# A change to a kernel

A Trainium2 kernel in Tile for eight cores. Each change is traced through the code before it is run; then its result is given, and at the end why.

## The inputs

From the reference program:

~~~python
kernel_name = 'mk_prb_d2_jaxref_r4_bbaa24'
~~~

The reference program's inputs, by name, type and shape, before any split over the cores:

~~~text
L0_attn_hidden_states: bfloat16 [16, 512, 256]
L0_attn_qkv_w: bfloat16 [768, 256]
L0_attn_q_norm_w: bfloat16 [256]
L0_attn_k_norm_w: bfloat16 [256]
L0_attn_lr_proj_w: bfloat16 [12, 256]
L0_attn_lr_proj_b: bfloat16 [12]
L0_attn_w0: bfloat16 [4, 128, 64]
L0_attn_w1: bfloat16 [4, 64, 128]
L0_attn_w2: bfloat16 [4, 128, 64]
L0_ffn_centroids: bfloat16 [16, 256]
L0_ffn_expert_biases: bfloat16 [16]
L0_ffn_Wr: bfloat16 [16, 256, 256]
L0_ffn_br: bfloat16 [16, 256]
L0_ffn_Ws: bfloat16 [2, 256, 256]
L0_ffn_bs: bfloat16 [2, 256]
L1_attn_gamma: bfloat16 [256]
L1_attn_w_qkv: bfloat16 [256, 3072]
L1_attn_w_out: bfloat16 [1024, 256]
L1_ffn_weight: bfloat16 [256, 256]
L1_ffn_alpha: bfloat16 [1]
L1_ffn_bias: bfloat16 [256]
~~~

## The kernel

This version passes the check below.

~~~python
import concourse.bass as bass
import concourse.tile as tile
from concourse import mybir
from concourse.masks import make_identity
FP32 = mybir.dt.float32
F16 = mybir.dt.float16
BF16 = mybir.dt.bfloat16
ACT = mybir.ActivationFunctionType
ALU = mybir.AluOpType
AX = mybir.AxisListType
NB = 2
S = 512
D = 256
NT = S // 128
NE = 16
NH = 16
NP = NH // 2
def input_shard_spec():
    return {"L0_attn_hidden_states": (("core_a", "core_b", "hbm"), None, None)}
def kernel(tc, ins, outs):
    nc = tc.nc
    with nc.allow_low_precision(reason="fp16 activations"), nc.allow_non_contiguous_dma(reason="small weights"):
        _body(tc, nc, ins, outs)
def _body(tc, nc, ins, outs):
    V, G, A, T = nc.vector, nc.gpsimd, nc.scalar, nc.tensor
    x_in = ins["L0_attn_hidden_states"]
    out = outs[0]
    from contextlib import ExitStack
    with ExitStack() as es:
        wp = es.enter_context(tc.sbuf_pool(name="weights", bufs=1))
        sb = es.enter_context(tc.sbuf_pool(name="work", bufs=1))
        ps = es.enter_context(tc.psum_pool(name="psum", bufs=1))
        dr = es.enter_context(tc.tile_pool(name="dram", bufs=2, space=bass.MemoryType.DRAM))
        def bank(tag, shape=(128, 512), dt=FP32):
            n = {"s": 4, "sm": 2, "acc": 2}[tag]
            return ps.tile(list(shape), dt, name="ps_" + tag, tag=tag, bufs=n)
        def small():
            return bank("sm")
        def small16():
            return bank("sm", (128, 1024), F16)
        xs = []
        for b in range(NB):
            xt = sb.tile([128, NT, D], BF16, name=f"xin{b}")
            nc.scalar.dma_start(out=xt[:], in_=x_in[b].rearrange("(t p) d -> p t d", p=128))
            xs.append(xt)
        def bcast(ap, n):
            return ap[:].rearrange("(o n) -> o n", o=1).to_broadcast([128, n])
        ebias = wp.tile([128, NE], BF16, name="ebias")
        nc.gpsimd.dma_start(out=ebias[:], in_=bcast(ins["L0_ffn_expert_biases"], NE))
        qnw = wp.tile([128, D], BF16, name="qnw")
        nc.gpsimd.dma_start(out=qnw[:], in_=bcast(ins["L0_attn_q_norm_w"], D))
        alpha = wp.tile([128, 1], BF16, name="alpha")
        nc.gpsimd.dma_start(out=alpha[:], in_=bcast(ins["L1_ffn_alpha"], 1))
        gam = wp.tile([128, 2], BF16, name="gam")
        nc.gpsimd.dma_start(out=gam[:], in_=ins["L1_attn_gamma"].rearrange("(k p) -> p k", p=128))
        brp = wp.tile([128, D], BF16, name="brp")
        V.memset(brp[:], 0.0)
        nc.gpsimd.dma_start(out=brp[0:16, :], in_=ins["L0_ffn_br"][:, :])
        nc.gpsimd.dma_start(out=brp[16:18, :], in_=ins["L0_ffn_bs"][:, :])
        fbias = wp.tile([1, D], BF16, name="fbias")
        nc.gpsimd.dma_start(out=fbias[:], in_=ins["L1_ffn_bias"][:].rearrange("(o n) -> o n", o=1))
        cT = wp.tile([128, 2, NE], BF16, name="cT")
        nc.sync.dma_start_transpose(out=cT[:], in_=ins["L0_ffn_centroids"][:, :])
        wqT = wp.tile([128, 2, D], BF16, name="wqT")
        nc.sync.dma_start_transpose(out=wqT[:], in_=ins["L0_attn_qkv_w"][0:D, :])
        w02 = wp.tile([128, 2, 4, 64], BF16, name="w02")
        nc.scalar.dma_start(out=w02[:, 0], in_=ins["L0_attn_w0"].rearrange("h c d -> c h d"))
        nc.scalar.dma_start(out=w02[:, 1], in_=ins["L0_attn_w2"].rearrange("h c d -> c h d"))
        w1T = wp.tile([128, 1, 256], BF16, name="w1T")
        nc.sync.dma_start_transpose(out=w1T[:], in_=ins["L0_attn_w1"].rearrange("h o k -> (h o) k"))
        wsT = wp.tile([128, 2, 2 * D], BF16, name="wsT")
        nc.sync.dma_start_transpose(out=wsT[:], in_=ins["L0_ffn_Ws"].rearrange("e o d -> (e o) d"))
        wr_rows = ins["L0_ffn_Wr"].rearrange("e o d -> (e o) d")
        wrT = []
        for c in range(2):
            w = sb.tile([128, 2, 8 * D], BF16, name=f"wrT{c}", tag="wrT", bufs=2)
            for j in range(2):
                nc.sync.dma_start_transpose(out=w[:, :, j * 1024:(j + 1) * 1024],
                                            in_=wr_rows[c * 2048 + j * 1024:c * 2048 + (j + 1) * 1024, :])
            wrT.append(w)
        identf = wp.tile([128, 128], F16, name="identf")
        make_identity(nc, identf[:])
        identb = wp.tile([128, 128], BF16, name="identb")
        V.tensor_copy(identb[:], identf[:])
        ones_r = wp.tile([1, 128], BF16, name="ones_r")
        V.memset(ones_r[:], 1.0)
        gz = [wp.tile([128, NT, 128], F16, name=f"gz{b}") for b in range(NB)]
        for b in range(NB):
            G.memset(gz[b][:], 0.0)
            G.memset(gz[b][:, :, 16:18], 0.5)
        epst = wp.tile([128, 2], FP32, name="epst")
        V.memset(epst[:, 0:1], 1e-5)
        V.memset(epst[:, 1:2], 1e-6)
        half = wp.tile([128, 2], FP32, name="half")
        V.memset(half[:, 0:1], 0.5)
        V.memset(half[:, 1:2], -0.5)
        ws = wp.tile([128, 2, D], F16, name="ws")
        wqs = wp.tile([128, 2, D], F16, name="wqs")
        w02T = wp.tile([128, 2, 2, 128], BF16, name="w02T")
        def setup0():
            V.tensor_tensor(out=wqs[:], in0=wqT[:], in1=qnw[:].unsqueeze(1).to_broadcast([128, 2, D]), op=ALU.mult)
            pst = bank("sm", (128, 2, 2, 128), BF16)
            for w in range(2):
                for p in range(2):
                    T.transpose(pst[:, w, p, :], w02[:, w, 2 * p:2 * p + 2, :].rearrange("p h d -> p (h d)"),
                                identb[:])
            A.activation(w02T[:], pst[:], ACT.Copy)
            wsum = sb.tile([128, 2, D], FP32, name="wsum", tag="sq", bufs=1)
            G.tensor_tensor(out=wsum[:], in0=wsT[:, :, 0:D], in1=wsT[:, :, D:2 * D], op=ALU.add)
            G.tensor_scalar(ws[:], wsum[:], 0.5, 0.0, op0=ALU.mult, op1=ALU.add)
        wqkv = wp.tile([128, 2, 3 * 1024], F16, name="wqkv")
        wo = wp.tile([128, 8, D], BF16, name="wo")
        wff = wp.tile([128, 2, D], BF16, name="wff")
        vaug = [wp.tile([128, NT, NH, 65], F16, name=f"vaug{b}") for b in range(NB)]
        def load1():
            raws = []
            for c in range(3):
                raw = sb.tile([128, 2, 1024], BF16, name="wraw", tag="pt", bufs=4)
                nc.sync.dma_start(out=raw[:], in_=ins["L1_attn_w_qkv"].rearrange("(k p) n -> p k n", p=128)
                                  [:, :, c * 1024:(c + 1) * 1024])
                raws.append(raw)
            return raws
        def load2():
            wfT = sb.tile([128, 2, D], BF16, name="wfT", tag="pt", bufs=4)
            nc.sync.dma_start_transpose(out=wfT[:], in_=ins["L1_ffn_weight"][:, :])
            nc.sync.dma_start(out=wo[:], in_=ins["L1_attn_w_out"].rearrange("(k p) n -> p k n", p=128))
            return wfT
        def setup1(raws, wfT):
            gam1 = wp.tile([128, 2, 2], FP32, name="gam1")
            G.tensor_scalar(gam1[:, 0, :], gam[:], 1.0, 1.0, op0=ALU.add, op1=ALU.mult)
            G.tensor_scalar(gam1[:, 1, :], gam[:], 1.0, 0.125, op0=ALU.add, op1=ALU.mult)
            yield
            for c in range(3):
                for k in range(2):
                    G.tensor_scalar(wqkv[:, k, c * 1024:(c + 1) * 1024], raws[c][:, k, :],
                                    gam1[:, 1 if c == 0 else 0, k:k + 1], 0.0, op0=ALU.mult, op1=ALU.add)
                    yield
            for b in range(NB):
                G.memset(vaug[b][:, :, :, 64:65], 1.0)
            ones_c = wp.tile([128, 128], FP32, name="ones_c")
            G.memset(ones_c[:], 1.0)
            alphaf = wp.tile([128, 1], FP32, name="alphaf")
            G.tensor_copy(alphaf[:], alpha[:])
            yield
            wabs = wp.tile([128, 1], FP32, name="wabs")
            wab = sb.tile([128, 2, D], BF16, name="wab", tag="tpn", bufs=2)
            A.activation(wab[:], wfT[:], ACT.Abs, accum_out=wabs[:])
            pd = small()
            T.matmul(pd[:, 0:1], lhsT=ones_c[:], rhs=wabs[:], start=True, stop=True)
            dl = wp.tile([128, 2], FP32, name="dl")
            V.tensor_scalar(dl[:, 0:1], pd[:, 0:1], 1.0 / (D * D), 0.7, op0=ALU.mult, op1=ALU.mult)
            V.tensor_scalar(dl[:, 1:2], dl[:, 0:1], -1.0, None, op0=ALU.mult)
            yield
            tp = sb.tile([128, 2, D], BF16, name="tp", tag="tpn", bufs=2)
            tn = sb.tile([128, 2, D], BF16, name="tn", tag="tpn", bufs=2)
            V.tensor_scalar(tp[:], wfT[:], dl[:, 0:1], alphaf[:], op0=ALU.is_gt, op1=ALU.mult)
            V.tensor_scalar(tn[:], wfT[:], dl[:, 1:2], alphaf[:], op0=ALU.is_lt, op1=ALU.mult)
            V.tensor_tensor(out=wff[:], in0=tp[:], in1=tn[:], op=ALU.subtract)
        def tr_pe(dst, src, eng):
            ptt = small16()
            v = ptt[:].rearrange("p (k s) -> p k s", k=2)
            for k in range(2):
                for t in range(NT):
                    T.transpose(v[:, k, t * 128:(t + 1) * 128], src[:, t, k * 128:(k + 1) * 128], identf[:])
            if eng is A:
                A.activation(dst[:], v, ACT.Copy)
            else:
                V.tensor_copy(dst[:], v)
        def tr_dma(dst, src):
            nc.sync.dma_start_transpose(out=dst[:], in_=src[:].rearrange("p t s -> p (t s)"))
        class St:
            pass
        sts = [St() for _ in range(NB)]
        def stat(name, shape):
            return sb.tile(list(shape), FP32, name=name, tag=name, bufs=2)
        def l0_ln(b):
            z, x = sts[b], xs[b]
            st = stat("st", (128, NT, 6))
            mv = stat("mv", (128, NT, 2))
            rstd = stat("rstd", (128, NT))
            for t in range(NT):
                V.bn_stats(st[:, t, :], x[:, t, :])
                V.bn_aggr(mv[:, t, :], st[:, t, :])
            A.activation(rstd[:], mv[:, :, 1], ACT.Sqrt, bias=epst[:, 0:1])
            V.reciprocal(rstd[:], rstd[:])
            yield
            xn = sb.tile([128, NT, D], F16, name="xn", tag="h2", bufs=4)
            for t in range(NT):
                V.tensor_scalar(xn[:, t, :], x[:, t, :], mv[:, t, 0:1], rstd[:, t:t + 1],
                                op0=ALU.subtract, op1=ALU.mult)
            r1 = stat("r1", (128, NT))
            nmr = stat("nmr", (128, NT))
            V.tensor_scalar(r1[:], rstd[:], 1.0, None, op0=ALU.add)
            V.scalar_tensor_tensor(nmr[:], mv[:, :, 0], -1.0, rstd[:], op0=ALU.mult, op1=ALU.mult)
            z.x1 = sb.tile([128, NT, D], FP32, name="x1", tag="x1", bufs=2)
            for t in range(NT):
                G.tensor_scalar(z.x1[:, t, :], x[:, t, :], r1[:, t:t + 1], nmr[:, t:t + 1],
                                op0=ALU.mult, op1=ALU.add)
            z.xnT = sb.tile([128, 2, S], F16, name="xnT", tag="xnT", bufs=2)
            tr_pe(z.xnT, xn, A if b else V)
            yield
        def l0_router(b):
            z = sts[b]
            xnT = z.xnT
            pr = small()
            prv = pr[:, 0:NT * NE].rearrange("p (t e) -> p t e", t=NT)
            for t in range(NT):
                for k in range(2):
                    T.matmul(prv[:, t, :], lhsT=xnT[:, k, t * 128:(t + 1) * 128], rhs=cT[:, k, :],
                             start=(k == 0), stop=(k == 1))
            def eb(ap):
                return ap[:].unsqueeze(2).to_broadcast([128, NT, NE])
            sh3 = (128, NT, NE)
            sc = stat("sc", sh3)
            V.tensor_tensor(out=sc[:], in0=prv, in1=ebias[:].unsqueeze(1).to_broadcast([128, NT, NE]), op=ALU.add)
            m1 = stat("m1", (128, NT))
            V.tensor_reduce(out=m1[:], in_=sc[:], axis=AX.X, op=ALU.max)
            sd = stat("sd", sh3)
            V.tensor_tensor(out=sd[:], in0=sc[:], in1=eb(m1), op=ALU.subtract)
            ex = stat("ex", sh3)
            A.activation(ex[:], sd[:], ACT.Exp)
            s2 = stat("s2", sh3)
            V.tensor_scalar(s2[:], sd[:], 0.0, -1e30, op0=ALU.is_ge, op1=ALU.mult)
            V.tensor_tensor(out=s2[:], in0=s2[:], in1=sd[:], op=ALU.add)
            m2 = stat("m2", (128, NT))
            V.tensor_reduce(out=m2[:], in_=s2[:], axis=AX.X, op=ALU.max)
            mask = stat("mask", sh3)
            V.tensor_tensor(out=mask[:], in0=sd[:], in1=eb(m2), op=ALU.is_ge)
            sm = stat("smx", (128, NT))
            V.tensor_reduce(out=sm[:], in_=ex[:], axis=AX.X, op=ALU.add)
            V.reciprocal(sm[:], sm[:])
            V.tensor_tensor(out=ex[:], in0=ex[:], in1=mask[:], op=ALU.mult)
            V.tensor_tensor(out=gz[b][:, :, 0:NE], in0=ex[:], in1=eb(sm), op=ALU.mult)
            yield
            pg = small16()
            for t in range(NT):
                T.transpose(pg[:, t * 128:(t + 1) * 128], gz[b][:, t, :], identf[:])
            z.gT = sb.tile([128, S], F16, name="gT", tag="gT", bufs=2)
            A.activation(z.gT[:], pg[:, 0:S], ACT.Copy)
            gd = dr.tile([NE, S], F16, name="gd", tag="gd")
            nc.sync.dma_start(out=gd[:], in_=z.gT[0:NE, :])
            z.gbs = [None] if b == 0 else []
            for c in range(len(z.gbs), 4):
                gb = sb.tile([128, 4, S], F16, name="gb", tag="gb", bufs=4)
                src = gd[c * 4:(c + 1) * 4, :].rearrange("e s -> (e s)").rearrange("(o n) -> o n", o=1)
                nc.sync.dma_start(out=gb[:].rearrange("p e s -> p (e s)"), in_=src.to_broadcast([128, 4 * S]))
                z.gbs.append(gb)
            yield
        def l0_q(b):
            z = sts[b]
            xnT = z.xnT
            ss = stat("ss", (128, NT))
            sh = stat("sh", (128, NT, 4))
            sqd = sb.tile([128, D], BF16, name="sqd", tag="sqd", bufs=2)
            qh = sb.tile([128, NT, D], F16, name="qh", tag="h2", bufs=4)
            sq = sb.tile([128, NT, D], FP32, name="sq", tag="sq", bufs=1)
            pws = []
            for a in range(2):
                t2 = slice(2 * a, 2 * a + 2)
                pq = bank("s")
                pw_ = bank("s")
                for dst, w in ((pq, wqT), (pw_, wqs)):
                    for c in range(2):
                        t = 2 * a + c
                        for k in range(2):
                            T.matmul(dst[:, c * D:(c + 1) * D], lhsT=xnT[:, k, t * 128:(t + 1) * 128],
                                     rhs=w[:, k, :], start=(k == 0), stop=(k == 1))
                for c in range(2):
                    A.activation(sqd[:], pq[:, c * D:(c + 1) * D], ACT.Square,
                                 accum_out=ss[:, 2 * a + c:2 * a + c + 1])
                A.activation(sq[:, t2], pw_[:].rearrange("p (c d) -> p c d", c=2), ACT.Square)
                V.tensor_reduce(out=sh[:, t2, :], in_=sq[:, t2].rearrange("p t (h d) -> p t h d", h=4),
                                axis=AX.X, op=ALU.add)
                pws.append(pw_)
                yield
            rms = stat("rms", (128, NT))
            A.activation(rms[:], ss[:], ACT.Sqrt, scale=1.0 / D, bias=epst[:, 1:2])
            shf = sh[:].rearrange("p t h -> p (t h)")
            A.activation(shf, shf, ACT.Sqrt)
            V.scalar_tensor_tensor(sh[:], rms[:].unsqueeze(2).to_broadcast([128, NT, 4]), 1e-5, sh[:],
                                   op0=ALU.mult, op1=ALU.add)
            V.reciprocal(sh[:], sh[:])
            for a in range(2):
                V.tensor_tensor(out=qh[:, 2 * a:2 * a + 2].rearrange("p t (h d) -> p (t h) d", h=4),
                                in0=pws[a][:].rearrange("p (g d) -> p g d", d=64),
                                in1=sh[:, 2 * a:2 * a + 2].rearrange("p t h -> p (t h)").unsqueeze(2)
                                .to_broadcast([128, 8, 64]), op=ALU.mult)
            yield
            qhT = sb.tile([128, 2, S], F16, name="qhT", tag="qhT", bufs=1)
            tr_pe(qhT, qh, A)
            yield
            z.hT = sb.tile([128, 4, S], F16, name="hT", tag="hT", bufs=2)
            for h in range(4):
                r = slice((h % 2) * 64, (h % 2) * 64 + 64)
                pab = []
                for w in range(2):
                    pw2 = bank("s")
                    T.matmul(pw2[:], lhsT=w02T[r, w, h // 2, :], rhs=qhT[r, h // 2, :], start=True, stop=True)
                    pab.append(pw2)
                sa = sb.tile([128, S], F16, name="sa", tag="sa", bufs=2)
                A.activation(sa[:], pab[0][:], ACT.Silu)
                V.tensor_tensor(out=z.hT[:, h, :], in0=sa[:], in1=pab[1][:], op=ALU.mult)
                yield
        def l0_moe(b):
            z = sts[b]
            accb = [bank("acc") for _ in range(2)]
            z.acc = [accb[t // 2][:, (t % 2) * D:(t % 2 + 1) * D] for t in range(NT)]
            acc = z.acc
            gus = {}
            def mkgu(c):
                gu = sb.tile([128, 4, 2, S], F16, name="gu", tag="gu", bufs=2)
                if z.gbs[c] is None:
                    pbs = []
                    for e in range(4):
                        pb = bank("s")
                        T.matmul(pb[:], lhsT=identf[:, c * 4 + e:c * 4 + e + 1].to_broadcast([128, 128]), rhs=z.gT[:],
                                 start=True, stop=True)
                        pbs.append(pb)
                    for e in range(4):
                        V.tensor_tensor(out=gu[:, e], in0=z.xnT[:],
                                        in1=pbs[e][:].unsqueeze(1).to_broadcast([128, 2, S]), op=ALU.mult)
                else:
                    for e in range(4):
                        eng = G if (b == 1 and e % 2 == 1) else V
                        eng.tensor_tensor(out=gu[:, e], in0=z.xnT[:],
                                          in1=z.gbs[c][:, e, :].unsqueeze(1).to_broadcast([128, 2, S]), op=ALU.mult)
                gus[c] = gu
            mkgu(0)
            yield
            if b == 0:
                for i in range(6):
                    T.matmul(acc[i % NT], lhsT=z.gT[:, 0:128], rhs=ws[:, i % 2, :], start=True, stop=True,
                             skip_group_check=True)
            for t in range(NT):
                ts = slice(t * 128, (t + 1) * 128)
                for k in range(2):
                    T.matmul(acc[t], lhsT=z.xnT[:, k, ts], rhs=ws[:, k, :], start=(k == 0 and t % 2 == 0), stop=False,
                             skip_group_check=True)
                T.matmul(acc[t], lhsT=z.gT[:, ts], rhs=brp[:], start=False, stop=False, skip_group_check=True)
            yield
            for c in range(4):
                if c + 1 < 4:
                    mkgu(c + 1)
                for t in range(NT):
                    ts = slice(t * 128, (t + 1) * 128)
                    for e in range(4):
                        for k in range(2):
                            ee = c * 4 + e
                            T.matmul(acc[t], lhsT=gus[c][:, e, k, ts],
                                     rhs=wrT[ee // 8][:, k, (ee % 8) * D:(ee % 8 + 1) * D],
                                     start=False, stop=False, skip_group_check=True)
                        if e % 2 == 1 and (c < 3 or e < 3):
                            yield
                    if c == 3:
                        for h in range(4):
                            T.matmul(acc[t][:, h * 64:(h + 1) * 64], lhsT=z.hT[:, h, ts],
                                     rhs=w1T[:, 0, h * 64:(h + 1) * 64], start=False, stop=(h == 3),
                                     skip_group_check=True)
                        yield
        def l0_post(b):
            z = sts[b]
            x1 = z.x1
            st2 = stat("st", (128, NT, 6))
            mv2 = stat("mv", (128, NT, 2))
            xh = sb.tile([128, NT, D], F16, name="xh", tag="h2", bufs=4)
            zr = sb.tile([128, NT, D], F16, name="zr", tag="h2", bufs=4)
            z.zT = sb.tile([128, 2, S], F16, name="zT", tag="zT", bufs=2)
            z.xhT = sb.tile([128, NT * 2, 128], F16, name="xhT", tag="xhT", bufs=2)
            for hf in range(2):
                t2 = slice(2 * hf, 2 * hf + 2)
                pv = stat("pv%d" % hf, (128, 2, 2))
                for t in (2 * hf, 2 * hf + 1):
                    V.tensor_tensor(out=x1[:, t, :], in0=z.acc[t], in1=x1[:, t, :], op=ALU.add)
                    V.bn_stats(st2[:, t, :], x1[:, t, :])
                    V.bn_aggr(mv2[:, t, :], st2[:, t, :])
                if b == 0:
                    A.activation(pv[:, 1, :], mv2[:, t2, 1], ACT.Sqrt, bias=epst[:, 0:1])
                    A.activation(pv[:, 0, :], mv2[:, t2, 1], ACT.Sqrt)
                    V.reciprocal(pv[:, 1, :], pv[:, 1, :])
                else:
                    V.tensor_copy(pv[:, 0, :], mv2[:, t2, 1])
                    V.tensor_scalar(pv[:, 1, :], mv2[:, t2, 1], 1e-5, None, op0=ALU.add)
                    G.tensor_tensor(out=pv[:], in0=pv[:], in1=half[:].unsqueeze(2).to_broadcast([128, 2, 2]),
                                    op=ALU.pow)
                yield
                rs2 = pv[:, 1, :]
                u2 = stat("u2%d" % hf, (128, 2))
                nm2 = stat("nm2%d" % hf, (128, 2))
                V.tensor_tensor(out=u2[:], in0=pv[:, 0, :], in1=rs2, op=ALU.mult)
                V.tensor_scalar(u2[:], u2[:], 1e-12 / 16.0, None, op0=ALU.max)
                V.reciprocal(u2[:], u2[:])
                V.tensor_tensor(out=u2[:], in0=u2[:], in1=rs2, op=ALU.mult)
                V.scalar_tensor_tensor(nm2[:], mv2[:, t2, 0], -1.0, rs2, op0=ALU.mult, op1=ALU.mult)
                for j in range(2):
                    t = 2 * hf + j
                    (G if b == 1 else V).tensor_scalar(zr[:, t, :], x1[:, t, :], mv2[:, t, 0:1], u2[:, j:j + 1],
                                                       op0=ALU.subtract, op1=ALU.mult)
                    G.tensor_scalar(xh[:, t, :], x1[:, t, :], pv[:, 1, j:j + 1], nm2[:, j:j + 1],
                                    op0=ALU.mult, op1=ALU.add)
                yield
                ptt = small16()
                v = ptt[:, 0:512].rearrange("p (k s) -> p k s", k=2)
                for k in range(2):
                    for j in range(2):
                        T.transpose(v[:, k, j * 128:(j + 1) * 128], zr[:, 2 * hf + j, k * 128:(k + 1) * 128], identf[:])
                yield
                V.tensor_copy(z.zT[:, :, hf * 256:(hf + 1) * 256], v)
            tr_dma(z.xhT, xh)
            yield
        def v_proj(b, t, c, tag, eng):
            zT = sts[b].zT
            pv = bank(tag)
            for k in range(2):
                T.matmul(pv[:], lhsT=zT[:, k, t * 128:(t + 1) * 128],
                         rhs=wqkv[:, k, 2048 + c * 512:2048 + (c + 1) * 512], start=(k == 0), stop=(k == 1))
            dst = vaug[b][:, t, c * 8:(c + 1) * 8, 0:64]
            src = pv[:].rearrange("p (h d) -> p h d", d=64)
            def fin():
                if eng is A:
                    A.activation(dst, src, ACT.Copy)
                else:
                    V.tensor_copy(dst, src)
            return eng, fin
        qks = {}
        pts = {}
        flags = {"acc_free": False}
        def qk_half(g, w, tag="sm"):
            b, p = divmod(g, NP)
            zT = sts[b].zT
            if w == 0:
                qks[g] = sb.tile([128, 2, S], F16, name="qk", tag="qk", bufs=3)
            qk = qks[g]
            pk = bank(tag)
            for k in range(2):
                T.matmul(pk[:], lhsT=wqkv[:, k, w * 1024 + p * 128:w * 1024 + (p + 1) * 128],
                         rhs=zT[:, k, :], start=(k == 0), stop=(k == 1))
            def fin():
                A.activation(qk[:, w, :], pk[:], ACT.Copy)
            return A, fin
        def attend(g, hh):
            b, p = divmod(g, NP)
            h = 2 * p + hh
            pt = pts.pop((g, hh))
            po = small()
            for _ in range(2 if g >= NP - LAG else 0):
                T.matmul(po[:, 260:512], lhsT=identf[:], rhs=wqkv[:, 0, 0:252], start=True, stop=True)
            pov = po[:, 0:NT * 65].rearrange("p (t d) -> p t d", t=NT)
            for it in range(NT):
                for jt in range(NT):
                    T.matmul(pov[:, it, :], lhsT=pt[:, it * NT + jt, :],
                             rhs=vaug[b][:, jt, h, :], start=(jt == 0), stop=(jt == NT - 1))
            ao = sts[b].ao
            def fin():
                rc = sb.tile([128, NT], FP32, name="rc", tag="rc", bufs=4)
                V.reciprocal(rc[:], pov[:, :, 64])
                V.tensor_tensor(out=ao[:, :, h * 64:(h + 1) * 64], in0=pov[:, :, 0:64],
                                in1=rc[:].unsqueeze(2).to_broadcast([128, NT, 64]), op=ALU.mult)
            return V, fin
        LAG = 2
        def layer1(g0, g1, side, side2):
            for g in range(g0, g1):
                if g < g1:
                    b, p = divmod(g, NP)
                    if p == 0:
                        sts[b].ao = sb.tile([128, NT, NH * 64], F16, name="ao", tag=("ao" if b == 0 else "gu"),
                                            bufs=(1 if b == 0 else 2))
                    qk = qks[g]
                    pe = [sb.tile([128, NT, S], F16, name="pe", tag="pe", bufs=4) for _ in range(2)]
                    nm = sb.tile([128, NT, 2], FP32, name="nm", tag="nm", bufs=4)
                for it in range(NT):
                    if g < g1:
                        p1 = [bank("s") for _ in range(2)]
                        for hh in range(2):
                            rr = slice(hh * 64, hh * 64 + 64)
                            T.matmul(p1[hh][:], lhsT=qk[rr, 0, it * 128:(it + 1) * 128], rhs=qk[rr, 1, :],
                                     start=True, stop=True)
                    fins = []
                    w = it - (2 if g + 1 == NP else 0)
                    if 0 <= w < 2 and g + 1 < g1:
                        fins.append(qk_half(g + 1, w))
                    if it >= 2 and g - LAG >= g0:
                        fins.append(attend(g - LAG, it - 2))
                    fins.extend(side(g, it))
                    if g < g1:
                        for hh in range(2):
                            V.tensor_reduce(out=nm[:, it, hh:hh + 1], in_=p1[hh][:], axis=AX.X, op=ALU.max,
                                            negate=True)
                        for hh in range(2):
                            A.activation(pe[hh][:, it, :], p1[hh][:], ACT.Exp, bias=nm[:, it, hh:hh + 1])
                            if hh == 0:
                                for e, f in fins:
                                    if e is A:
                                        f()
                    for e, f in fins:
                        if e is V or g >= g1:
                            f()
                    side2(g, it)
                    if g == g1 - 1:
                        if it == 0:
                            for hh in range(2):
                                pts[g, hh] = sb.tile([128, NT * NT, 128], F16, name="pt", tag="pt", bufs=4)
                        for hh in range(2 if it % 2 else 0):
                            nc.sync.dma_start_transpose(out=pts[g, hh][:, (it - 1) * NT:(it + 1) * NT, :],
                                                        in_=pe[hh][:, it - 1:it + 1, :].rearrange("p t s -> p (t s)"))
                if g < g1 - 1:
                    for hh in range(2):
                        pt = sb.tile([128, NT * NT, 128], F16, name="pt", tag="pt", bufs=4)
                        nc.sync.dma_start_transpose(out=pt[:], in_=pe[hh][:].rearrange("p t s -> p (t s)"))
                        pts[g, hh] = pt
        def project_out(b):
            z = sts[b]
            z.y = sb.tile([128, NT, D], BF16, name="y", tag="y", bufs=2)
            pf = [bank("acc") for _ in range(2)]
            pfs = [pf[t // 2][:, (t % 2) * D:(t % 2 + 1) * D] for t in range(NT)]
            for t in range(NT):
                T.matmul(pfs[t], lhsT=ones_r[:], rhs=fbias[:], start=(t % 2 == 0), stop=False, skip_group_check=True)
                for k in range(2):
                    T.matmul(pfs[t], lhsT=z.xhT[:, t * 2 + k, :], rhs=wff[:, k, :], start=False, stop=False,
                             skip_group_check=True)
            yield
            for p in range(NP):
                pa = small16()
                for t in range(NT):
                    T.transpose(pa[:, t * 128:(t + 1) * 128], z.ao[:, t, p * 128:(p + 1) * 128], identf[:])
                aoT = sb.tile([128, NT, 128], F16, name="aoT", tag="h2", bufs=4)
                A.activation(aoT[:], pa[:, 0:512].rearrange("p (c s) -> p c s", c=NT), ACT.Copy)
                yield
                for t in range(NT):
                    T.matmul(pfs[t], lhsT=aoT[:, t, :], rhs=wo[:, p, :], start=False, stop=(p == NP - 1),
                             skip_group_check=True)
                if p < NP - 1:
                    yield
            for t in range(NT):
                V.tensor_tensor(out=z.y[:, t, :], in0=pfs[t], in1=z.x1[:, t, :], op=ALU.add)
            yield
        def gather(b, hf):
            y = sts[b].y
            t2 = slice(2 * hf, 2 * hf + 2)
            every = sb.tile([128, 8, 2 * D], BF16, name="every", tag="wrT", bufs=2)
            with tc.collective(replica_groups=[list(range(8))], shared_outs=[every[:]], sems=1) as cc:
                (recv,) = cc.sems
                cc.remote_dma_broadcast_einops(every[:], y[:, t2].rearrange("p t d -> p (t d)"),
                                               remote_sem=recv, repeat="R p f -> S p R f")
                cc.wait_inc(recv, 16, acquire=[every[:]])
            ov = out.rearrange("(r b) (t p) d -> b p r t d", b=NB, p=128)
            for r in range(8):
                eng = nc.sync if r % 2 == 0 else nc.scalar
                eng.dma_start(out=ov[b][:, r, t2], in_=every[:, r, :].rearrange("p (t d) -> p t d", t=2))
        from itertools import chain
        def run(gen):
            for _ in gen:
                pass
        def weave2(ga, gb):
            live = [ga, gb]
            while live:
                for q in list(live):
                    try:
                        next(q)
                    except StopIteration:
                        live.remove(q)
                yield
        def weave(ga, gb):
            live = [ga, gb]
            while live:
                for q in list(live):
                    try:
                        next(q)
                    except StopIteration:
                        live.remove(q)
        EN = mybir.EngineType
        with tc.manual_schedule(engines={EN.Pool, EN.SP}):
            run(l0_ln(0))
            r0 = l0_router(0)
            next(r0)
            setup0()
            run(r0)
            raws = load1()
            su = setup1(raws, load2())
            weave(l0_moe(0), chain(l0_q(0), l0_ln(1), su, l0_router(1)))
            run(l0_post(0))
            run(l0_q(1))
        sidegen = chain(l0_moe(1), l0_post(1))
        def step(gen):
            try:
                next(gen)
                return True
            except StopIteration:
                return False
        proj = {}
        done = [0]
        def side(g, it):
            if g < 2:
                u = g * 4 + it
                return [v_proj(0, u // 2, u % 2, "sm", A if u % 2 else V)]
            if NP <= g < NP + 2:
                u = (g - NP) * 4 + it
                return [v_proj(1, u // 2, u % 2, "acc", A if u % 2 else V)]
            return []
        def side2(g, it):
            if 1 <= g < NP:
                n = 2 if (g < 6 and it != 1) else 1
                for _ in range(n):
                    step(sidegen)
                if g == NP - 1 and it == 1:
                    run(sidegen)
            elif NP + 2 <= g < NP + 6:
                if g == NP + 2 and it == 0:
                    proj[0] = project_out(0)
                    step(proj[0])
                step(proj[0])
            elif g >= NP + 6:
                if g == NP + 6 and it == 0:
                    run(proj[0])
                    proj[1] = project_out(1)
                    step(proj[1])
                step(proj[1])
        for e, f in [qk_half(0, 0, "s"), qk_half(0, 1, "s")]:
            f()
        with tc.manual_schedule(engines={EN.PE, EN.DVE, EN.Activation}):
            layer1(0, 2 * NP, side, side2)
        with tc.manual_schedule(engines={EN.PE, EN.DVE, EN.Activation}):
            last = 2 * NP - 1
            for g, hh, n in ((last - 1, 0, 1), (last - 1, 1, 5), (last, 0, 0), (last, 1, 0)):
                attend(g, hh)[1]()
                for _ in range(n):
                    step(proj[1])
            run(proj[1])
        for b in range(NB):
            for hf in range(2):
                gather(b, hf)
~~~

## The check

Each version is built for the chip and then run in the instruction-level simulator with its race detector on. The run must end, and the outputs must be finite and agree with the reference within bounds. A version can fail by a data race, a semaphore race, a deadlock, NaN or inf, wrong values, a read of memory that it has not written, or a refusal by the build. The simulator fills memory that was never written with NaN and refuses most reads of bytes that still belong to an earlier tile. Tile gives a tile its slot at its first write; tiles of one tag take their slots in the order in which the code first writes them, while other ready work may be reordered; a deadlock over slots is found when the kernel is built.

## Change 1, to the kernel above

~~~diff
--- before.py
+++ after.py
@@ -1,6 +1,7 @@
 import concourse.bass as bass
 import concourse.tile as tile
 from concourse import mybir
+from concourse.libnrt import PhysicalAddress, get_dma_mask_from_physical, logical_to_physical_core_id
 from concourse.masks import make_identity
 FP32 = mybir.dt.float32
 F16 = mybir.dt.float16
@@ -533,19 +534,35 @@
             for t in range(NT):
                 V.tensor_tensor(out=z.y[:, t, :], in0=pfs[t], in1=z.x1[:, t, :], op=ALU.add)
             yield
-        def gather(b, hf):
+        ov = out.rearrange("(r b) (t p) d -> b p r t d", b=NB, p=128)
+        def gather(b, n, tag):
             y = sts[b].y
-            t2 = slice(2 * hf, 2 * hf + 2)
-            every = sb.tile([128, 8, 2 * D], BF16, name="every", tag="wrT", bufs=2)
-            with tc.collective(replica_groups=[list(range(8))], shared_outs=[every[:]], sems=1) as cc:
-                (recv,) = cc.sems
-                cc.remote_dma_broadcast_einops(every[:], y[:, t2].rearrange("p t d -> p (t d)"),
-                                               remote_sem=recv, repeat="R p f -> S p R f")
-                cc.wait_inc(recv, 16, acquire=[every[:]])
-            ov = out.rearrange("(r b) (t p) d -> b p r t d", b=NB, p=128)
-            for r in range(8):
-                eng = nc.sync if r % 2 == 0 else nc.scalar
-                eng.dma_start(out=ov[b][:, r, t2], in_=every[:, r, :].rearrange("p (t d) -> p t d", t=2))
+            tn = NT // n
+            every = [sb.tile([128, 8, tn * D], BF16, name="every", tag=tag, bufs={"wrT": 2, "gb": 4}[tag])
+                     for _ in range(n)]
+            with tc.collective(replica_groups=[list(range(8))], shared_outs=[e[:] for e in every], sems=n,
+                               alternate_barrier_sems=True) as cc:
+                for arm in tc.SwitchCoreId([mybir.EngineType.Pool]):
+                    rank = arm.logical % 8
+                    phys = [logical_to_physical_core_id(arm.logical - rank + r, arm.node_id_4, trn_type="TRN2")
+                            for r in range(8)]
+                    if rank == 0:
+                        cc.wait_entry_barrier(synchronizes=[e[:] for e in every])
+                        for c in range(n):
+                            inc = sum(get_dma_mask_from_physical(phys[r], phys[0]).bit_count() for r in range(1, 8))
+                            cc.wait_inc(cc.sems[c], inc, acquire=[every[c][:]])
+                    else:
+                        root = PhysicalAddress.from_phys(phys[0], node_id=arm.node_id_4)
+                        for c in range(n):
+                            cc.remote_dma(every[c][:, rank, :],
+                                          y[:, c * tn:(c + 1) * tn].rearrange("p t d -> p (t d)"),
+                                          remote_sem=cc.sems[c], pid=root.pnc, routing_id=root.rid,
+                                          dma_engine_mask=get_dma_mask_from_physical(phys[rank], phys[0]))
+            def store(c, r, eng):
+                ts = slice(c * tn, (c + 1) * tn)
+                src = y[:, ts] if r == 0 else every[c][:, r, :].rearrange("p (t d) -> p t d", t=tn)
+                eng.dma_start(out=ov[b][:, r, ts], in_=src)
+            return store
         from itertools import chain
         def run(gen):
             for _ in gen:
@@ -587,7 +604,7 @@
             except StopIteration:
                 return False
         proj = {}
-        done = [0]
+        stores = []
         def side(g, it):
             if g < 2:
                 u = g * 4 + it
@@ -611,9 +628,15 @@
             elif g >= NP + 6:
                 if g == NP + 6 and it == 0:
                     run(proj[0])
+                    put0 = gather(0, 2, "wrT")
+                    stores.extend((put0, c, r) for c in range(2) for r in range(8))
                     proj[1] = project_out(1)
                     step(proj[1])
                 step(proj[1])
+                for _ in range(2):
+                    if it > 0 and stores:
+                        put0, c, r = stores.pop(0)
+                        put0(c, r, nc.sync)
         for e, f in [qk_half(0, 0, "s"), qk_half(0, 1, "s")]:
             f()
         with tc.manual_schedule(engines={EN.PE, EN.DVE, EN.Activation}):
@@ -625,6 +648,9 @@
                 for _ in range(n):
                     step(proj[1])
             run(proj[1])
-        for b in range(NB):
-            for hf in range(2):
-                gather(b, hf)
+        for put0, c, r in stores:
+            put0(c, r, nc.sync)
+        put = gather(1, NT, "gb")
+        for c in range(NT):
+            for r in range(8):
+                put(c, r, nc.sync if r % 2 == 0 else nc.scalar)
~~~

### Trace

1. The hunks, in order.
 - Import: `PhysicalAddress`, `get_dma_mask_from_physical`, `logical_to_physical_core_id`.
 - `gather`: `n` tiles `every` of tag `wrT` or `gb`, `n` semaphores, a per-core switch on Pool, peers sending into rank 0's tiles; it returns a function `store`.
 - `done` becomes the list `stores`.
 - `side2`: at g = NP+6, it = 0, `gather(0, 2, "wrT")` is issued inside layer 1, and 12 of the 16 stores are drained on SP.
 - Tail: leftover stores, then `gather(1, NT, "gb")` with stores on SP and Activation.

2. Shapes. `gather(0, 2, "wrT")` has tn = 2, so each tile is 8 * 512 * 2 = 8192 bytes per partition. A `wrT` tile is 2 * 2048 * 2 = 8192. Two tiles, two slots. `gather(1, 4, "gb")` has tn = 1, so 8 * 256 * 2 = 4096 bytes; `gb` is 4 * 512 * 2 = 4096. Four tiles, four slots. No pool grows.

3. Are the slots free? The last readers of `wrT` and `gb` are in `l0_moe(1)`. It is finished by `if g == NP - 1 and it == 1: run(sidegen)`, that is g = 7; the first gather is written at g = 14. Three `gb` tiles come from b = 0 (`z.gbs = [None]`) and four from b = 1, all read by `mkgu` in those generators. Each gather needs exactly its tag's slot count, and no later tile of either tag is written. No slot cycle arises.

4. Is y complete? `run(proj[0])` precedes `gather(0, ...)`. `project_out` yields 1 + 15 + 1 = 17 times; g = 10 to 13 gives 1 + 16 = 17 steps, with the final add into `z.y` before the last yield, so `run` only finishes the generator. `run(proj[1])` precedes the second gather. Tag `y` has two slots for two tiles. `y[:, c * tn:(c + 1) * tn]` covers 0:2 and 2:4, then 0:1 to 3:4. Each send reads written bytes.

5. Destinations. Sender `rank` writes `every[c][:, rank, :]` in core 0, width tn * D, matching the source. Seven senders name seven rows, so no two remote writes overlap. Row 0 is written by nobody. Does the root read it? `src = y[:, ts] if r == 0` takes the root's own result instead. On the root, rows 1 to 7 and y cover the output. `ov[b][:, r, ts]` has the old indexing with new slices, each element named once.

6. Semaphore counts. The old call waited for 16 with eight senders. The new wait is `sum(get_dma_mask_from_physical(phys[r], phys[0]).bit_count() for r in range(1, 8))`, and each sender passes the mask `get_dma_mask_from_physical(phys[rank], phys[0])`: the same function with the same source and destination. If each engine in the mask posts one increment, the root waits for exactly the full count. The Trainium skill's DMA page says each participating engine's last descriptor is an ordered +1, and that only the full count means all data landed. The remote call's own increments are not printed, but the construction agrees with that rule. Each chunk c has its own `cc.sems[c]`, so chunk 1's early increments cannot satisfy chunk 0's wait. That is the hazard the page warns of with a shared semaphore, and it is avoided.

7. Is the barrier reused unsafely? In the old broadcast every core waited for all cores, so none could run a collective ahead. Now a nonroot core sends and goes on, and could enter the second collective before the root has consumed the first barrier. `alternate_barrier_sems=True` is passed and there are exactly two collectives, so by its name the second takes the other semaphore set. The root, which sends nothing, calls `wait_entry_barrier` explicitly; the nonroot arms have sends, whose wait on the barrier lies inside the builder and is not printed. The printed lines show no two increments meeting one wait.

8. Ordering at the root. `acquire=[every[c][:]]` on the wait ties tile c to its arrival, and the stores read that tile afterwards. The dependency tracker orders the SP stores behind the Pool wait. Stores taken at it = 1, 2, 3 of g = 14 and 15 number 2 * 3 * 2 = 12; the remaining 4 go in the loop after `run(proj[1])`. `stores` is iterated there without popping, but nothing drains it later, so none is lost or repeated.

9. The loop rebinds the name `put0`: `put0, c, r = stores.pop(0)`. It becomes local to `side2`, and in the same function `put0 = gather(...)` assigns it too. The generator expression in `extend` closes over `put0`, but `extend` consumes it at once. No stale binding.

10. Transposes near remote writes. At g = 14 and 15 layer 1 still issues `dma_start_transpose` for `pt`. The skill's hang page says remote writes that close a cycle together with transposes in flight can hang the core. Tile serializes transposes against remote sends, which covers each sender. The data edges all lead to core 0, and the root's only outgoing traffic is barrier semaphores; data sends follow the barrier, so outgoing root writes of the same collective precede the arrivals. A second barrier write by the root comes at the tail of the code, after the transposes of `last` have completed. The first barrier's writes may neighbour transposes, but no data arrives before them. No cycle with data is seen.

11. Can the engines wait in a ring? Root SP stores wait for peers' sends; those sends need the peers' own `y`, earlier in their programs, and the root's barrier increment, which needs the old `wrT` uses to be over. Transposes queued behind root stores are delayed, not needed by any peer's first send. No wait leads back.

12. Pool legality. The sends move SBUF to SBUF, and no PSUM operand appears. The switch names only Pool, and the manual schedule names PE, DVE and Activation, so the Pool block lies outside the fixed order. The stores added in `side2` go to SP, also outside it.

13. Nonroot cores. `store` sits outside the switch, so cores 1 to 7 also copy `every[c][:, r, :]` for r = 1 to 7 to their `out`, though nobody wrote these bytes on those cores. Does that fail the check? The bytes hold old `wrT` or `gb` data, not never-written memory, so the fill alone gives no NaN. A refusal is possible if ownership is checked by actual writes on each core; a value failure is possible if every core's output is compared. `shared_outs=[e[:] for e in every]` declares the tiles as outputs of the collective on all cores, so the tile owns the slot by that declaration. Which cores' outputs are compared is not printed. This stays open and is the main risk.

14. Weighing. On the root every byte, count, slot and barrier closes. The riskiest new access is the store of rows 1 to 7; on the root `cc.wait_inc(cc.sems[c], inc, acquire=[every[c][:]])` closes it. On the other cores the read returns leftover data, and the verdict depends on whether their outputs or reads are judged. Nothing printed shows that they are, and the root-only design reads as consistent with core 0's output being the result. The forecast is a pass, with the read of unwritten rows on other cores as the leading alternative.

Verdict before the run: it passes the check (chance of passing: 60 in 100).

### Result

The version read memory that it had not written, or went out of bounds.

~~~text
concourse.bass_interp.WorkerFailure: Worker process crashed during simulation: 2 (exit code 1), 4 (exit code 1), 5 (exit code 1), 6 (exit code 1), 8 (exit code 1)
Worker 2 raised RuntimeError: Attempt to read data for sbuf tensor every_2413 (id: 270) accessed memory that's potentially conflicting with
- wrT0_134 (line 77, id: 19)
(The other workers' errors are in this exception's `raised`, and on stderr.)
~~~

## Why change 1 failed

Another version passed the same check. Against the failing version:

~~~diff
--- before.py
+++ after.py
@@ -535,11 +535,16 @@
                 V.tensor_tensor(out=z.y[:, t, :], in0=pfs[t], in1=z.x1[:, t, :], op=ALU.add)
             yield
         ov = out.rearrange("(r b) (t p) d -> b p r t d", b=NB, p=128)
-        def gather(b, n, tag):
+        def landing(n, tag):
+            every = [sb.tile([128, 8, NT // n * D], BF16, name="every", tag=tag, bufs={"wrT": 2, "gb": 4}[tag])
+                     for _ in range(n)]
+            for e in every:
+                G.memset(e[:, 1:8, :], 0.0)
+            return every
+        def gather(b, every):
             y = sts[b].y
+            n = len(every)
             tn = NT // n
-            every = [sb.tile([128, 8, tn * D], BF16, name="every", tag=tag, bufs={"wrT": 2, "gb": 4}[tag])
-                     for _ in range(n)]
             with tc.collective(replica_groups=[list(range(8))], shared_outs=[e[:] for e in every], sems=n,
                                alternate_barrier_sems=True) as cc:
                 for arm in tc.SwitchCoreId([mybir.EngineType.Pool]):
@@ -605,6 +610,7 @@
                 return False
         proj = {}
         stores = []
+        every = {}
         def side(g, it):
             if g < 2:
                 u = g * 4 + it
@@ -622,13 +628,15 @@
                     run(sidegen)
             elif NP + 2 <= g < NP + 6:
                 if g == NP + 2 and it == 0:
+                    every[0] = landing(2, "wrT")
+                    every[1] = landing(NT, "gb")
                     proj[0] = project_out(0)
                     step(proj[0])
                 step(proj[0])
             elif g >= NP + 6:
                 if g == NP + 6 and it == 0:
                     run(proj[0])
-                    put0 = gather(0, 2, "wrT")
+                    put0 = gather(0, every[0])
                     stores.extend((put0, c, r) for c in range(2) for r in range(8))
                     proj[1] = project_out(1)
                     step(proj[1])
@@ -650,7 +658,7 @@
             run(proj[1])
         for put0, c, r in stores:
             put0(c, r, nc.sync)
-        put = gather(1, NT, "gb")
+        put = gather(1, every[1])
         for c in range(NT):
             for r in range(8):
                 put(c, r, nc.sync if r % 2 == 0 else nc.scalar)
~~~

The message reports a read of `every_2413` on worker 2 whose bytes still belong to `wrT0_134`. `gather` fills its tiles only by `cc.remote_dma(every[c][:, rank, :], ...)`, and every peer aims at `phys[0]`, so rows 1 to 7 land on rank 0 alone. No local instruction writes a `wrT`-tagged `every`.

`store`, however, stands outside the switch: `every[c][:, r, :]` for r = 1 to 7 is read on every core. On a core that received nothing those bytes are still the Wr weights. The rule, that such a read is refused, is given by the check and shown by the message. That only nonzero ranks lack the data follows from the code; the failed workers named are 2, 4, 5, 6 and 8.

The repair's `G.memset(e[:, 1:8, :], 0.0)` in `landing` runs on all cores, before the first gather, and makes rows 1 to 7 the new tile's own bytes. Row 0 needs none, since `store` takes `y` there. On the root the arriving rows replace the zeros; elsewhere zeros are stored. This satisfies the read rule without delivering any peer's data to those cores.

On a chip the load would return leftover weights into the nonroot cores' `out`. Whether anything uses those outputs is not printed, so harm there is unclear; rank 0's result does not depend on them.

The trace in hindsight. Step 13 found the exact place and let it go. It stated that the bytes hold "old `wrT` or `gb` data, not never-written memory", left refusal as conditional ("if ownership is checked by actual writes"), and step 14 then leaned on "core 0's output being the result". But the check's own text refuses a read of bytes that still belong to an earlier tile, and the kernel runs on eight cores, so the comparison of outputs was beside the point. The claim that `shared_outs=[e[:] for e in every]` gives the tile its slot's bytes was assumed; nothing printed says a declaration counts as a write on a core that receives nothing.

Step 5 closed on "On the root" alone, although `store` has no rank test.

Step 8 has the SP stores ordered by "the Pool wait"; `cc.wait_inc` by default executes no wait and makes later accesses to the acquired buffers wait. The nonroot arms announce nothing; after the join their stores wait for the root arm's count, but the join pads the semaphore up to it there, so that wait is met although no row has arrived.

To carry over. When an all-core broadcast becomes a send to one root, check every later read of the landing tile on the cores that no longer receive: unless it is guarded by rank or written locally, it reads the slot's previous tile or never-written memory.
